# Macaron transformer block: expert feed-forward, causal linear attention, expert feed-forward

A Trainium2 kernel in raw Bass, and a series of changes to it. Each change is traced through the code, then its result is given.

The kernel keeps 8192 tokens in SBUF as 16 groups of 512 and runs a half-weighted top-2 mixture-of-experts layer, linear attention, and the expert layer again. Five hand-written engine streams cooperate: SP and Pool move rows, PE multiplies split fp16 high and low parts, ACT evaluates functions and evacuates PSUM, and DVE does routing and elementwise work. Routed rows are scattered to DRAM by expert, then read back as 72 blocks of 256 rows through the double-buffered `xe`, `eT`, `eh32`, `ehT` and `ey`. The second routing pass is interleaved with attention, Pool, ACT, PE and DVE each handling groups m, m + 1 and m + 2 in one iteration. Counting semaphores with explicit totals order the engines, and `drain` orders dependent instructions on one engine.

## The inputs

The reference program's inputs, by name, type and shape:

~~~text
L0_attn_x: float32 [32, 256, 128]
L0_attn_W_attn: float32 [128, 384]
L0_attn_b_attn: float32 [384]
L0_attn_W_proj: float32 [128, 128]
L0_attn_b_proj: float32 [128]
L0_ffn_gate_w: float32 [128, 8]
L0_ffn_Wg: float32 [8, 128, 352]
L0_ffn_Wu: float32 [8, 128, 352]
L0_ffn_Wd: float32 [8, 352, 128]
L0_ffn_Sg: float32 [128, 176]
L0_ffn_Su: float32 [128, 176]
L0_ffn_Sd: float32 [176, 128]
~~~

## The kernel

This version passes the check below. Parts that the changes do not touch are left out, as marked.

~~~python
from contextlib import ExitStack
import concourse.bass as bass
from concourse import mybir
F32, F16, I32, U32 = mybir.dt.float32, mybir.dt.float16, mybir.dt.int32, mybir.dt.uint32
ALU = mybir.AluOpType
ACT = mybir.ActivationFunctionType
AX = mybir.AxisListType
P = 128
D = 128
E = 8
K = 2
FI = 352
FS = 176
B, S = 32, 256
T = B * S
TILE = P
NJ = 4
GT = NJ * TILE
NG = T // GT
HEADS, HD = 16, 8
BLK = 256
HALVES = BLK // P
NBLK = T * K // BLK + E
NC = 3
FP = NC * P
SC = 2
UNITS = SC * 2
SW = FS // SC
REGION = T + BLK
ROWS = E * REGION + E * BLK
WORDS = 130
NOTOK = float(1 << 20)
SX, SWT, SH, SY, SBIAS = 10, 8, 2, 4, 10
EPS_LN, EPS_DEN = 1e-5, 1e-6
VD = HD + 1
KVW = HEADS * HD * VD
PHASES = 5
def macaron(nc, x, w_attn, b_attn, w_proj, b_proj, gate_w, wg, wu, wd, sg, su, sd, out):
    ctx = ExitStack()
    with ctx:
        def sb(name, shape, dt=F32):
            return ctx.enter_context(nc.sbuf_tensor(name, shape, dt))
        def ps(name, shape, dt=F32):
            return ctx.enter_context(nc.psum_tensor(name, shape, dt))
        def sem(name):
            return ctx.enter_context(nc.semaphore(name))
        routed = nc.dram_tensor("routed_rows", (ROWS, WORDS), F32).ap()
        result = nc.dram_tensor("expert_results", (K * T, D), F32).ap()
        X = sb("X", [P, T // P * D])
        PR = sb("PR", [P, NG * NJ * K])
        WG = sb("WG", [P, 2, E * FP], F16)
        WU = sb("WU", [P, 2, E * FP], F16)
        WD = sb("WD", [P, 2, E * NC * D], F16)
        GW = sb("GW", [P, 2, E], F16)
        SGW = sb("SGW", [P, 2, FS], F16)
        SUW = sb("SUW", [P, 2, FS], F16)
        SDW = sb("SDW", [P, 2, SC * D], F16)
        AW = sb("AW", [P, 2, 3 * D], F16)
        PW = sb("PW", [P, 2, D], F16)
        WSIZE = E * NC * D
# ... lines 61 to 63 left out
        def reused(pattern, **sizes):
            n, at = 1, taken[0]
            for size in sizes.values():
                n *= size
            taken[0] += n
            return space[:, at:at + n].rearrange(pattern, **sizes)
# ... lines 70 to 124 left out
        eh32 = [sb(f"eh32{u}", [P, NC * BLK]) for u in range(2)]
        ehT = [sb(f"ehT{u}", [P, 2, NC, BLK], F16) for u in range(2)]
        ey = [sb(f"ey{u}", [P, HALVES, D]) for u in range(2)]
        second = sb("second", [P, HALVES])
        places = sb("places", [P, NBLK * HALVES], U32)
        eidx = [sb(f"eidx{u}", [P, HALVES], U32) for u in range(2)]
        Y = [reused("p (k j d) -> p k j d", k=K, j=NJ, d=D) for u in range(2)]
        xa = sb("xa", [P, 2, NJ, D], F16)
        xaT = sb("xaT", [P, 2, GT], F16)
        relu = reused("p (q a d) -> p q a d", q=2, a=2, d=2 * D)
        expo = sb("expo", [P, 2, 2, 2 * D])
        qk = sb("qk", [P, 2, 2, 2 * D])
        val = sb("val", [P, 2, 2, HEADS, VD])
        kv = reused("p (q a w) -> p q a w", q=2, a=2, w=KVW)
        prod = sb("prod", [P, 2, KVW])
        num = reused("p (j h v) -> p j h v", j=NJ, h=HEADS, v=VD)
        rden = sb("rden", [P, NJ, HEADS])
        y32 = reused("p (j d) -> p j d", j=NJ, d=D)
        ya = sb("ya", [P, 2, NJ, D], F16)
        yaT = sb("yaT", [P, 2, GT], F16)
        is_row = sb("is_row", [P, 2])
        f_state = [0]
        PSUM = ps("PSUM", [P, 8 * 512])
        def bank(n, m=1):
            return PSUM[:, 512 * n:512 * (n + m)]
        PT = bank(0).bitcast(F16)
        PL = bank(1)
        PG = [bank(2), bank(3)]
        PO = bank(4)
        KV0 = (3 * 512 - KVW) // 2
        PKV = bank(5, 3)[:, KV0:KV0 + KVW]
        PE_T = bank(7).bitcast(F16)
        PE_Y = bank(6)
# ... lines 158 to 166 left out
        s_scat = [sem("s_scat0"), sem("s_scat1")]
        s_base, s_pad, s_tab = sem("s_base"), sem("s_pad"), sem("s_tab")
        s_xe = [sem("s_xe0"), sem("s_xe1")]
        s_et, s_eT, s_egu, s_esil, s_eh32, s_ehi, s_eh, s_ey, s_eyb, s_eidx = (
            sem("s_et"), sem("s_eT"), sem("s_egu"), sem("s_esil"), sem("s_eh32"), sem("s_ehi"), sem("s_eh"),
            sem("s_ey"), sem("s_eyb"), sem("s_eidx"))
        s_res = [sem("s_res0"), sem("s_res1")]
        s_Y = [sem("s_Y0"), sem("s_Y1")]
        s_comb, s_weighed, s_dev = sem("s_comb"), sem("s_weighed"), sem("s_dev")
# ... lines 176 to 180 left out
        s_out = sem("s_out")
        def wait(eng, s, v):
            if not isinstance(v, int) or v > 0:
                eng.wait_ge(s, v)
        def phase_end(eng, n):
            eng.drain().then_inc(s_phase, 1)
            eng.wait_ge(s_phase, PHASES * n)
# ... lines 188 to 205 left out
        def SLOT(n, u):
            first = f_state[0] == 0
            return u if first else 0
        def cols(n, width, at=0, size=None):
            return bass.ds(n * width + at, width if size is None else size)
        def X3(n):
            return X[:, cols(n, GT)].rearrange("p (j d) -> p j d", j=NJ)
        block = ctx.enter_context(nc.Block())
        @block.sync
        def _(sp):
            def tokens(ap, g):
                return ap[g * GT:(g + 1) * GT, :].rearrange("(j p) d -> p j d", p=P)
            sp.dma_start(X3(0), tokens(x, 0)).then_inc(s_x0, 16)
            sp.dma_start(X3(1), tokens(x, 1)).then_inc(s_x0, 16)
            o = 0
            for w, n in ((gate_w, E), (sg, FS), (su, FS), (w_attn, 3 * D), (w_proj, D)):
                sp.dma_start(small_w[:, o:o + n], w).then_inc(s_load0, 16)
                o += n
            for c in range(SC):
                sp.dma_start(small_w[0:SW, o:o + D], sd[c * SW:(c + 1) * SW, :]).then_inc(s_load0, 16)
                o += D
            sp.wait_ge(s_zero, 1)
            for r in range(2):
                sp.dma_start(bias_f[r:r + 1, 0:3 * D], b_attn.rearrange("(a n) -> a n", a=1)).then_inc(s_load0, 16)
                sp.dma_start(bias_f[r:r + 1, 3 * D:4 * D], b_proj.rearrange("(a n) -> a n", a=1)).then_inc(s_load0, 16)
            for g in range(2, NG):
                sp.dma_start(X3(g), tokens(x, g)).then_inc(s_x1, 16)
            for n, w in enumerate((wg, wu)):
                sp.dma_start(expert_w[n][:, 0:E * FI].rearrange("p (e i) -> p e i", e=E),
# ... lines 235 to 240 left out
            def pads(f):
                wait(sp, s_base, f + 1)
                for e in range(E):
                    at = sp.value_load(base_i[0:1, e:e + 1], min_val=e * REGION, max_val=e * REGION + T)
                    sp.dma_start(routed[bass.ds(at, BLK), :].rearrange("(h p) w -> p h w", p=P),
                                 pad_rows[:, :, :]).then_inc(s_pad, 16)
                sp.wait_ge(s_pad, 16 * (E * (f + 2)))
            def load_block(f):
                def step(n, u):
                    m = n - f * NBLK
                    wait(sp, s_eT, n - 1)
                    at = sp.value_load(row_i[0:1, bass.ds(m, 1)], min_val=0, max_val=ROWS - BLK)
                    sp.dma_start(xe[u][:, :, :], routed[bass.ds(at, BLK), :].rearrange("(h p) w -> p h w", p=P)
                                 ).then_inc(s_xe[u], 16)
                return step
            def load_results(n, u):
                wait(sp, s_comb, n - 1)
                for k in range(K):
                    g = n % NG if isinstance(n, int) else n - n_off[0]
                    sp.dma_start(Y[u][:, k, :, :],
                                 result[bass.ds(g * GT + k * T, GT), :].rearrange("(j p) d -> p j d", p=P)
                                 ).then_inc(s_Y[u], 16)
            sp.wait_ge(s_const, 1)
            for e in range(E):
                sp.dma_start(routed[E * REGION + e * BLK:E * REGION + (e + 1) * BLK, :].rearrange("(h p) w -> p h w", p=P),
# ... lines 266 to 275 left out
            def store(n, u):
                g = n - NG
                sp.wait_ge(s_comb, n + 1)
                sp.dma_start(out[bass.ds(g * GT, GT), :].rearrange("(j p) d -> p j d", p=P), X3(g)).then_inc(s_out, 16)
            load_results(NG, 0)
            load_results(NG + 1, 1)
# ... lines 282 to 285 left out
            for u in range(2):
                store(2 * NG - 2 + u, u)
            sp.wait_ge(s_out, 16 * NG)
        @block.gpsimd
        def _(pool):
# ... lines 291 to 325 left out
            def scatter(n, u):
# ... lines 327 to 332 left out
                for k in range(K):
                    for j in range(NJ):
                        pool.indirect_dma_start(routed, bass.IndirectOffsetOnAxis(ap=idx[u][:, k, j:j + 1], axis=0),
                                                row[u][:, j, :], None).then_inc(s_scat[u], 16)
            def results(n, u):
                wait(pool, s_res[u], (n - u) * (16 * HALVES // 2))
                pool.wait_ge(s_eyb, n + 1)
                pool.tensor_copy(eidx[u][:, :], places[:, cols(n - f_now[0] * NBLK, HALVES)])
                pool.drain()
                for h in range(HALVES):
                    pool.indirect_dma_start(result, bass.IndirectOffsetOnAxis(ap=eidx[u][:, h:h + 1], axis=0),
                                            ey[u][:, h, :], None, bounds_check=K * T - 1, oob_is_err=False
                                            ).then_inc(s_res[u], 16)
            def low(n, dst, slot, high, s_high, s_low):
                pool.wait_ge(s_high, n + 1)
                pool.tensor_tensor(dst, xn[:, slot, :, :], high, ALU.subtract).then_inc(s_low, 1)
            def outer(m, q, a):
                pool.wait_ge(s_phi, m * 2 + (q + 1))
                k4 = qk[:, q, a, D:2 * D].rearrange("p (h i j) -> p h i j", h=HEADS, j=1).to_broadcast([P, HEADS, HD, VD])
                v4 = val[:, q, a, :, :].rearrange("p h (i j) -> p h i j", i=1).to_broadcast([P, HEADS, HD, VD])
                pool.tensor_tensor(kv[:, q, a, :].rearrange("p (h i j) -> p h i j", h=HEADS, i=HD), k4, v4, ALU.mult
                                   ).then_inc(s_kv, 1)
            def combine(g, u):
                pool.wait_ge(s_weighed, g + 1)
                for k in range(K):
                    pool.tensor_tensor(X3(g), X3(g), Y[u][:, k, :, :], ALU.add)
                    last = pool.drain()
                last.then_inc(s_comb, 1)
            def row_low(n, u):
                low(n, row[u][:, :, D // 2:D].bitcast(F16), SLOT(n, u), row[u][:, :, 0:D // 2].bitcast(F16), s_hi, s_lo)
            f_now = [0]
            for f in range(2):
                f_now[0] = f_state[0] = f
                if f == 0:
                    def step(n, u):
                        if not isinstance(n, int) or n < NG - 1:
                            row_low(n + 1, 1 - u)
                        scatter(n, u)
                    row_low(0, 0)
                    pairs(pool, 0, NG, step)
                else:
                    def step(m, u, route, attend, ready):
                        if attend:
                            outer(m + 1, 1, 0)
                        if route:
                            row_low(m + NG, u)
                        if attend:
                            outer(m + 1, 1, 1)
                        if ready:
                            low(m + 2, xa[:, 1, :, :], 1, xa[:, 0, :, :], s_ahi, s_alo)
                            if not (isinstance(m, int) and m == NG - 3):
                                combine(m + 3, 1 - u)
                            outer(m + 2, 0, 0)
                            outer(m + 2, 0, 1)
                        if route:
                            scatter(m + NG, u)
                    for q in range(2):
# ... lines 390 to 396 left out
                for u in range(2):
                    pool.wait_ge(s_res[u], 16 * HALVES * NBLK // 2 * (f + 1))
                phase_end(pool, 2 * f + 2)
        @block.scalar
        def _(act):
# ... lines 402 to 412 left out
            def expert_weights(n):
                act.wait_ge(s_wload[n], 16 if n < 2 else 16 * NC)
                if n < 2:
                    W = (WG, WU)[n]
# ... lines 417 to 429 left out
            def high(n, u, g):
                act.wait_ge(s_dev, n - u + 2 if f_state[0] == 0 else g + (NG + 3))
                wait(act, s_scat[u], (n - u) * (16 * K * NJ // 2))
                normalize(SLOT(n, u), g)
                act.activation(row[u][:, :, 0:D // 2].bitcast(F16), xn[:, SLOT(n, u), :, :], ACT.Copy).then_inc(s_hi, 1)
            def evacuate(n, u):
                act.wait_ge(s_pt, n + 1)
                act.activation(xT[u][:, :, :], PT[:, :].rearrange("p (a t) -> p a t", a=2), ACT.Copy).then_inc(s_xT, 1)
            def shared_silu(n, c, h):
                act.wait_ge(s_sgu, n * UNITS + (c * 2 + h + 1))
                act.activation(ssil[:, c, h * GT // 2:(h + 1) * GT // 2], PG[h][0:SW, 0:GT // 2], ACT.Silu,
                               scale=2.0 ** -(SX + SWT)).then_inc(s_ssil, 1)
            def shared_high(n):
                act.wait_ge(s_sh32, n * UNITS + UNITS)
                wait(act, s_so, n)
                act.activation(shT[:, 0, :, :], sh32[:, :, :], ACT.Copy).then_inc(s_shhi, 1)
            def tanh(n):
                act.wait_ge(s_vtop, n + 1)
                act.activation(th[:, :], vtop[:, 0, :], ACT.Tanh, scale=0.5 * 2.0 ** -(SX + SWT)).then_inc(s_th, 1)
            def norm_high(m):
                act.wait_ge(s_dev, m + (NG + 1))
                normalize(1, m)
                act.activation(xa[:, 0, :, :], xn[:, 1, :, :], ACT.Copy).then_inc(s_ahi, 1)
            def norm_evacuate(m):
                act.wait_ge(s_at, m + 1)
                act.activation(xaT[:, :, :], PT[:, :].rearrange("p (a t) -> p a t", a=2), ACT.Copy).then_inc(s_aT, 1)
            def features(m, q, a):
                act.wait_ge(s_qkv, m * NJ + (2 * q + a + 1))
                z = PG[a]
                act.activation(relu[:, q, a, :], z[:, 0:2 * D], ACT.Relu, scale=2.0 ** -(SX + SWT))
                act.activation(expo[:, q, a, :], z[:, 0:2 * D], ACT.Exp, scale=2.0 ** -(SX + SWT))
                act.activation(val[:, q, a, :, 0:HD], z[:, 2 * D:3 * D].rearrange("p (h j) -> p h j", h=HEADS), ACT.Copy,
                               scale=2.0 ** -(SX + SWT)).then_inc(s_qkvb, 1)
            def weigh(g, u):
                act.wait_ge(s_Y[u], (g - u) * (16 * K // 2) + 16 * K)
                for k in range(K):
                    for j in range(NJ):
                        last = act.activation(Y[u][:, k, j, :], Y[u][:, k, j, :], ACT.Copy,
                                              scale=PR[:, cols(g, NJ * K, j * K + k, 1)])
                last.then_inc(s_weighed, 1)
            def y_high(m):
                act.wait_ge(s_y32, m + 1)
                act.activation(ya[:, 0, :, :], y32[:, :, :], ACT.Copy, scale=float(2 ** SY)).then_inc(s_yhi, 1)
            def y_evacuate(m):
                act.wait_ge(s_yt, m + 1)
                act.activation(yaT[:, :, :], PT[:, :].rearrange("p (a t) -> p a t", a=2), ACT.Copy).then_inc(s_yT, 1)
            def silu(n, u):
                act.wait_ge(s_egu, n + 1)
                act.activation(esil[u][:, :], PSUM[:, 1536 * u:1536 * u + 768], ACT.Silu,
                               scale=2.0 ** -(SX + SWT)).then_inc(s_esil, 1)
            def hi(n, u):
                act.wait_ge(s_eh32, n + 1)
                act.activation(ehT[u][:, 0, :, :], eh32[u][:, :].rearrange("p (c t) -> p c t", c=NC), ACT.Copy
                               ).then_inc(s_ehi, 1)
            def results(n, u):
                act.wait_ge(s_ey, n + 1)
                wait(act, s_res[u], res_value(n, u))
                act.activation(ey[u][:, :, :], PE_Y[:, 0:BLK].rearrange("p (h d) -> p h d", h=HALVES), ACT.Copy,
                               scale=0.5 * 2.0 ** -(SH + SWT)).then_inc(s_eyb, 1)
            def res_value(n, u):
                return (n - u) * (16 * HALVES // 2)
            def experts(f):
                n0, n1 = f * NBLK, (f + 1) * NBLK
                def step(n, u):
                    silu(n, u)
                    hi(n - 1, 1 - u)
                    results(n - 2, u)
                silu(n0, 0)
                silu(n0 + 1, 1)
                hi(n0, 0)
                with act.Fori(0, (NBLK - 2) // 2) as i:
                    step(i * 2 + (n0 + 2), 0)
                    step(i * 2 + (n0 + 3), 1)
                hi(n1 - 1, 1)
                results(n1 - 2, 0)
                results(n1 - 1, 1)
# ... lines 506 to 520 left out
            def streams(m, u, route, attend, ready):
                n = m + NG
                if route:
                    high(n, u, m)
                if ready:
                    norm_high(m + 2)
                if route:
                    evacuate(n, u)
                if ready:
                    norm_evacuate(m + 2)
                    if not (isinstance(m, int) and m == NG - 3):
                        weigh(m + 3, 1 - u)
                    for q in range(2):
                        for a in range(2):
                            features(m + 2, q, a)
                if attend:
                    y_high(m + 1)
                if route:
                    tanh(n)
                    for h in range(2):
                        shared_silu(n, 0, h)
                if attend:
                    y_evacuate(m + 1)
                if route:
                    for h in range(2):
                        shared_silu(n, 1, h)
                    shared_high(n)
            f_state[0] = 0
            high(0, 0, 0)
            evacuate(0, 0)
# ... lines 551 to 561 left out
        def _(pe):
            def product(dst, a, b, start=True, stop=True):
                pe.matmul(dst, a[0], b[0], start=start, stop=False)
                pe.matmul(dst, a[0], b[1], start=False, stop=False)
                return pe.matmul(dst, a[1], b[0], start=False, stop=stop)
            def transpose_group(src, s):
                for part in range(2):
                    for j in range(NJ):
                        mm = pe.transpose(PT[:, part * GT + j * P:part * GT + (j + 1) * P], src(part, j), ident[:, :])
                mm.then_inc(s, 1)
            def transposes(n, u, m=None):
                pe.wait_ge(s_lo, n + 1)
                if m is None:
                    wait(pe, s_xT, n)
                else:
                    pe.wait_ge(s_yT, m + 1)
                transpose_group(lambda part, j: row[u][:, j, part * D // 2:(part + 1) * D // 2].bitcast(F16), s_pt)
            def logits(n, u):
# ... lines 580 to 584 left out
                mm.then_inc(s_lg, 1)
            def gate_up(n, u, c, h, last=False):
                i = c * 2 + h
                if c == 1 or f_state[0] == 0 or last:
                    wait(pe, s_sh32, n * UNITS + (i - 1))
                w = slice(c * SW, (c + 1) * SW)
                t = slice(h * GT // 2, (h + 1) * GT // 2)
                xh = [xT[u][:, a, t] for a in range(2)]
                product(PG[h][0:SW, 0:GT // 2], [SGW[:, 0, w], SGW[:, 1, w]], xh)
                product(PG[h][0:SW, GT // 2:GT], [SUW[:, 0, w], SUW[:, 1, w]], xh).then_inc(s_sgu, 1)
            def positions(n):
                pe.wait_ge(s_chosen, n + 1)
                pos = PL[:, 64:64 + (NJ + 1) * E]
                ch = chosen[:, :, :].rearrange("p j e -> p (j e)")
                pe.matmul(pos[:, 0:NJ * E], before[:, :], ch, start=True, stop=False, skip_group_check=True)
                for d in range(1, NJ + 1):
                    mm = pe.matmul(pos[:, d * E:(NJ + 1) * E], ones16[:, :], ch[:, 0:(NJ + 1 - d) * E], start=False,
                                   stop=(d == NJ), skip_group_check=True)
                mm.then_inc(s_pos, 1)
            def down(n, m=None):
                pe.wait_ge(s_sh, n + 1)
                if m is None:
                    wait(pe, s_sdone, n)
                else:
                    pe.wait_ge(s_adone, m + 1)
                for j in range(NJ):
                    t = slice(j * P, (j + 1) * P)
                    for c in range(SC):
                        h = slice(c * D, (c + 1) * D)
                        mm = product(PO[:, j * D:(j + 1) * D], [shT[:, 0, c, t], shT[:, 1, c, t]],
                                     [SDW[0:SW, 0, h], SDW[0:SW, 1, h]], start=(c == 0), stop=(c == SC - 1))
                mm.then_inc(s_so, 1)
# ... lines 617 to 621 left out
            def qkv_products(m, q, a):
                j = 2 * q + a
                if q == 0:
# ... lines 625 to 627 left out
                    else:
                        wait(pe, s_qkvb, m * NJ)
                else:
                    pe.wait_ge(s_qkvb, m * NJ + (a + 1))
                t = slice(j * P, (j + 1) * P)
                pe.matmul(PG[a][:, 0:3 * D], rows_a[:, :], bias[:, 0:3 * D], start=True, stop=False)
                product(PG[a][:, 0:3 * D], [xaT[:, 0, t], xaT[:, 1, t]], [AW[:, 0, :], AW[:, 1, :]], start=False
                        ).then_inc(s_qkv, 1)
            def running_sums(m, q, a):
                j = 2 * q + a
                pe.wait_ge(s_kv, m * NJ + (j + 1))
                wait(pe, s_cumu, m * NJ + j)
                for lo, hi in ((0, 512 - KV0), (512 - KV0, 1024 - KV0), (1024 - KV0, KVW)):
                    mm = pe.matmul(PKV[:, lo:hi], upto[:, :], kv[:, q, a, lo:hi], start=True, stop=(a == 0))
                    if a:
                        mm = pe.matmul(PKV[:, lo:hi], ones32[:, :], kv[:, q, 0, lo:hi], start=False, stop=True)
                mm.then_inc(s_cum, 1)
            def y_transposes(m, ready):
                pe.wait_ge(s_ylo, m + 1)
                if ready:
                    pe.wait_ge(s_aT, m + 2)
                transpose_group(lambda part, j: ya[:, part, j, :], s_yt)
            def project(m):
                pe.wait_ge(s_yT, m + 1)
                if not isinstance(m, int) or m > 1:
                    pe.wait_ge(s_sdone, m + (NG - 1))
                for j in range(NJ):
                    t = slice(j * P, (j + 1) * P)
                    pe.matmul(PO[:, j * D:(j + 1) * D], rows_p[:, :], bias[:, 3 * D:4 * D], start=True, stop=False)
                    mm = product(PO[:, j * D:(j + 1) * D], [yaT[:, 0, t], yaT[:, 1, t]], [PW[:, 0, :], PW[:, 1, :]],
                                 start=False)
                mm.then_inc(s_ao, 1)
            def block_transposes(n, u):
                pe.wait_ge(s_xe[u], (n - u) * 8 + 16)
                wait(pe, s_eT, n)
                for part in range(2):
                    for h in range(HALVES):
                        at = part * BLK + h * P
                        mm = pe.transpose(PE_T[:, at:at + P],
                                          xe[u][:, h, part * D // 2:(part + 1) * D // 2].bitcast(F16), ident[:, :])
                mm.then_inc(s_et, 1)
            def block_gate_up(n, u, m):
                e = pe.value_load(exp_i[0:1, bass.ds(m, 1)], min_val=0, max_val=E - 1)
                pe.wait_ge(s_eT, n + 1)
                wait(pe, s_eh32, n - 1)
                for W, o in ((WG, 0), (WU, NC * BLK)):
                    for c in range(NC):
                        w = [W[:, a, bass.ds(e * FP + c * P, P)] for a in range(2)]
                        at = 1536 * u + o + c * BLK
                        mm = product(PSUM[:, at:at + BLK], w, [eT[u][:, 0, :], eT[u][:, 1, :]])
                mm.then_inc(s_egu, 1)
            def block_down(n, u, m):
                e = pe.value_load(exp_i[0:1, bass.ds(m, 1)], min_val=0, max_val=E - 1)
                pe.wait_ge(s_eh, n + 1)
                wait(pe, s_eyb, n)
                for h in range(HALVES):
                    t = slice(h * P, (h + 1) * P)
                    for c in range(NC):
                        w = [WD[:, a, bass.ds(e * (NC * D) + c * D, D)] for a in range(2)]
                        mm = product(PE_Y[:, h * D:(h + 1) * D], [ehT[u][:, 0, c, t], ehT[u][:, 1, c, t]], w,
                                     start=(c == 0), stop=(c == NC - 1))
                mm.then_inc(s_ey, 1)
            def experts(f):
                n0, n1 = f * NBLK, (f + 1) * NBLK
                def step(n, u, down=True, ahead=True):
                    block_gate_up(n, u, n - n0)
                    if ahead:
                        block_transposes(n + 1, 1 - u)
                    if down:
                        block_down(n - 2, u, n - n0 - 2)
                block_transposes(n0, 0)
                step(n0, 0, down=False)
                step(n0 + 1, 1, down=False)
                with pe.Fori(0, (NBLK - 4) // 2) as i:
                    step(i * 2 + (n0 + 2), 0)
                    step(i * 2 + (n0 + 3), 1)
                step(n1 - 2, 0)
                step(n1 - 1, 1, ahead=False)
                block_down(n1 - 2, 0, NBLK - 2)
                block_down(n1 - 1, 1, NBLK - 1)
            pe.wait_ge(s_const2, 1)
            pe.wait_ge(s_wprep, 2)
            def first_ffn(n, u):
# ... lines 711 to 718 left out
            def streams(m, u, route, attend, ready):
                n = m + NG
                if attend:
                    running_sums(m + 1, 0, 1)
                    running_sums(m + 1, 1, 0)
                if route:
                    transposes(n, u, m)
                if ready:
                    attention_transposes(m + 2)
                if route:
                    logits(n, u)
                if attend:
                    running_sums(m + 1, 1, 1)
                if route:
                    positions(n)
                if ready:
                    for q in range(2):
                        for a in range(2):
                            qkv_products(m + 2, q, a)
                if route:
                    if ready:
                        pe.wait_ge(s_qkvb, (m + 2) * NJ + NJ)
                    for h in range(2):
                        gate_up(n, u, 0, h, last=not ready)
                if attend:
                    y_transposes(m + 1, ready)
                if route:
                    for h in range(2):
                        gate_up(n, u, 1, h)
                if attend:
                    project(m + 1)
                if ready:
                    running_sums(m + 2, 0, 0)
                if route:
                    down(n, m + 1 if attend else m)
            f_state[0] = 0
            transposes(0, 0)
            pairs(pe, 0, NG, first_ffn)
# ... lines 757 to 765 left out
        def _(dve):
            def low(dst, src, high, scale):
                return dve.scalar_tensor_tensor(out=dst, in0=src, scalar=float(2 ** scale), in1=high,
                                                op0=ALU.mult, op1=ALU.subtract)
# ... lines 770 to 788 left out
            def expert_weights(n):
                dve.wait_ge(s_whi, n + 2)
                if n < 2:
                    W = (WG, WU)[n]
# ... lines 793 to 798 left out
            def moments(slot, g):
# ... lines 800 to 803 left out
                for j in range(NJ):
                    dve.bn_aggr(mv[:, slot, j, :], stats[:, slot, j, :])
            def deviations(count):
                v, y, a = var[:, :, :], rstd[:, :, :], newton[:, :, :]
                dve.drain()
# ... lines 809 to 823 left out
            def choose(n, u, g):
                dve.wait_ge(s_lg, n + 1)
                dve.tensor_copy(lg[:, :, :], PL[:, 0:NJ * E].rearrange("p (j e) -> p j e", j=NJ))
                dve.drain()
                mine = lg[:, :, :].rearrange("p j (e f) -> p j e f", f=1).to_broadcast([P, NJ, E, E])
                theirs = lg[:, :, :].rearrange("p j (f e) -> p j f e", f=1).to_broadcast([P, NJ, E, E])
                dve.tensor_tensor(better[:, :, :, :], theirs, mine, ALU.is_gt)
                dve.tensor_tensor(equal[:, :, :, :], theirs, mine, ALU.is_equal)
                dve.drain()
                dve.tensor_tensor(equal[:, :, :, :], equal[:, :, :, :], lower[:, :, :, :], ALU.mult)
                dve.drain()
                dve.tensor_tensor(better[:, :, :, :], better[:, :, :, :], equal[:, :, :, :], ALU.add)
                dve.drain()
                dve.tensor_reduce(rank[:, :, :], better[:, :, :, :], AX.X, ALU.add)
                dve.drain()
                dve.tensor_scalar(chosen[:, :, :], rank[:, :, :], float(K), None, ALU.is_lt).then_inc(s_chosen, 1)
                for k in range(K):
                    dve.tensor_scalar(pick[:, k, :, :], rank[:, :, :], float(k), None, ALU.is_equal)
                dve.drain()
                lk = lg[:, :, :].rearrange("p (k j) e -> p k j e", k=1).to_broadcast([P, K, NJ, E])
                dve.tensor_tensor(pk[:, :, :, :], pick[:, :, :, :], lk, ALU.mult)
                dve.tensor_tensor(posb[:, :, :], pick[:, 0, :, :], expert_no[:, :, :], ALU.mult)
                dve.drain()
                dve.tensor_reduce(vtop[:, :, :], pk[:, :, :, :], AX.X, ALU.add)
                dve.tensor_reduce(row[u][:, :, WORDS - 1], posb[:, :, :], AX.X, ALU.add)
                if not isinstance(n, int) or n >= 2:
                    dve.tensor_scalar(row[u][:, :, WORDS - 2], row[u][:, :, WORDS - 2], float(2 * GT), None, ALU.add)
                dve.drain()
                dve.tensor_tensor(vtop[:, 0, :], vtop[:, 0, :], vtop[:, 1, :], ALU.subtract).then_inc(s_vtop, 1)
            def place(n, u, g):
                dve.wait_ge(s_pos, n + 1)
                pos = PL[:, 64:64 + (NJ + 1) * E].rearrange("p (j e) -> p j e", j=NJ + 1)
                bj = base[:, :].rearrange("p (j e) -> p j e", j=1).to_broadcast([P, NJ, E])
                dve.tensor_tensor(posb[:, :, :], pos[:, 0:NJ, :], bj, ALU.add)
                dve.drain()
                dve.tensor_tensor(base[:, :], base[:, :], pos[:, NJ, :], ALU.add)
                pb = posb[:, :, :].rearrange("p (k j) e -> p k j e", k=1).to_broadcast([P, K, NJ, E])
                dve.tensor_tensor(pk[:, :, :, :], pick[:, :, :, :], pb, ALU.mult)
                dve.drain()
                dve.tensor_reduce(dstf[u][:, :, :], pk[:, :, :, :], AX.X, ALU.add).then_inc(s_route, 1)
                dve.wait_ge(s_th, n + 1)
                pr = PR[:, cols(g, NJ * K)].rearrange("p (j k) -> p j k", k=K)
                for k in range(K):
                    dve.tensor_scalar(pr[:, :, k], th[:, :], 0.5 - k, 0.5, ALU.mult, ALU.add)
            def shared(n, c, h):
                dve.wait_ge(s_ssil, n * UNITS + (c * 2 + h + 1))
                t = slice(h * GT // 2, (h + 1) * GT // 2)
                dve.scalar_tensor_tensor(out=sh32[:, c, t], in0=PG[h][0:SW, GT // 2:GT], scalar=2.0 ** (SH - SX - SWT),
                                         in1=ssil[:, c, t], op0=ALU.mult, op1=ALU.mult).then_inc(s_sh32, 1)
            def shared_low(n):
                dve.wait_ge(s_shhi, n + 1)
                low(shT[:, 1, :, :], sh32[:, :, :], shT[:, 0, :, :], 0).then_inc(s_sh, 1)
            def shared_add(n, g):
                dve.wait_ge(s_so, n + 1)
                xg = X[:, cols(g, GT)]
                dve.scalar_tensor_tensor(out=xg, in0=PO[:, :], scalar=0.5 * 2.0 ** -(SH + SWT), in1=xg,
                                         op0=ALU.mult, op1=ALU.add).then_inc(s_sdone, 1)
            def tables(f):
                dve.drain()
                dve.tensor_copy(base_i[:, :], base[:, :]).then_inc(s_base, 1)
# ... lines 884 to 919 left out
            def block_mult(n, u):
                dve.wait_ge(s_esil, n + 1)
                at = 1536 * u + NC * BLK
                dve.scalar_tensor_tensor(out=eh32[u][:, :], in0=PSUM[:, at:at + NC * BLK], scalar=2.0 ** (SH - SX - SWT),
                                         in1=esil[u][:, :], op0=ALU.mult, op1=ALU.mult).then_inc(s_eh32, 1)
            def block_in(n, u, m):
                dve.wait_ge(s_et, n + 1)
                dve.tensor_scalar(second[:, :], xe[u][:, :, WORDS - 1], eb[:, bass.ds(m, 1)], float(T),
                                  ALU.not_equal, ALU.mult)
                dve.drain()
                dve.tensor_tensor(places[:, cols(m, HALVES)], second[:, :], xe[u][:, :, WORDS - 2], ALU.add)
                dve.tensor_copy(eT[u][:, :, :], PE_T[:, 0:2 * BLK].rearrange("p (a t) -> p a t", a=2)).then_inc(s_eT, 1)
            def block_low(n, u):
                dve.wait_ge(s_ehi, n + 1)
                low(ehT[u][:, 1, :, :], eh32[u][:, :].rearrange("p (c t) -> p c t", c=NC), ehT[u][:, 0, :, :], 0
                    ).then_inc(s_eh, 1)
            def experts(f):
                n0, n1 = f * NBLK, (f + 1) * NBLK
                def step(n, u, ahead=True):
                    if ahead:
                        block_in(n + 1, 1 - u, n + 1 - n0)
                    block_low(n - 1, 1 - u)
                    block_mult(n, u)
                block_in(n0, 0, 0)
                block_in(n0 + 1, 1, 1)
                block_mult(n0, 0)
                block_in(n0 + 2, 0, 2)
                block_low(n0, 0)
                block_mult(n0 + 1, 1)
                with dve.Fori(0, (NBLK - 4) // 2) as i:
                    step(i * 2 + (n0 + 2), 0)
                    step(i * 2 + (n0 + 3), 1)
                step(n1 - 2, 0)
                step(n1 - 1, 1, ahead=False)
                block_low(n1 - 1, 1)
            def combine(n, u, g):
                dve.wait_ge(s_Y[u], (n - u) * (16 * K // 2) + 16 * K)
                xs = X3(g)
                for k in range(K):
                    for j in range(NJ):
                        dve.scalar_tensor_tensor(out=xs[:, j, :], in0=Y[u][:, k, j, :],
                                                 scalar=PR[:, cols(g, NJ * K, j * K + k, 1)], in1=xs[:, j, :],
                                                 op0=ALU.mult, op1=ALU.add)
                    if k == 0:
                        dve.drain()
                dve.drain().then_inc(s_comb, 1)
            def features(m, q):
                dve.wait_ge(s_qkvb, m * NJ + (2 * q + 2))
                dve.scalar_tensor_tensor(out=qk[:, q, :, :], in0=expo[:, q, :, :], scalar=1.0, in1=relu[:, q, :, :],
                                         op0=ALU.min, op1=ALU.add).then_inc(s_phi, 1)
            def attend(m, q, a):
                j = 2 * q + a
                dve.wait_ge(s_cum, m * NJ + (j + 1))
                q4 = qk[:, q, a, 0:D].rearrange("p (h i j) -> p h i j", h=HEADS, j=1).to_broadcast([P, HEADS, HD, VD])
                dve.tensor_tensor(prod[:, a, :].rearrange("p (h i j) -> p h i j", h=HEADS, i=HD),
                                  PKV[:, :].rearrange("p (h i j) -> p h i j", h=HEADS, i=HD), q4, ALU.mult).then_inc(s_cumu, 1)
                dve.drain()
                dve.tensor_reduce(num[:, j, :, :], prod[:, a, :].rearrange("p (h i j) -> p h j i", h=HEADS, i=HD),
                                  AX.X, ALU.add)
            def divide(m):
                dve.drain()
                dve.tensor_scalar(rden[:, :, :], num[:, :, :, HD], EPS_DEN, None, ALU.add)
                dve.drain()
                dve.reciprocal(rden[:, :, :], rden[:, :, :])
                dve.drain()
                dve.tensor_tensor(y32[:, :, :].rearrange("p j (h i) -> p j h i", h=HEADS), num[:, :, :, 0:HD],
                                  rden[:, :, :].rearrange("p j (h i) -> p j h i", i=1).to_broadcast([P, NJ, HEADS, HD]),
                                  ALU.mult).then_inc(s_y32, 1)
            def y_low(m):
                dve.wait_ge(s_yhi, m + 1)
                low(ya[:, 1, :, :], y32[:, :, :], ya[:, 0, :, :], SY).then_inc(s_ylo, 1)
            def attention_add(m):
                dve.wait_ge(s_ao, m + 1)
                xg = X[:, cols(m, GT)]
                dve.scalar_tensor_tensor(out=xg, in0=PO[:, :], scalar=2.0 ** -(SY + SWT), in1=xg, op0=ALU.mult,
                                         op1=ALU.add).then_inc(s_adone, 1)
                dve.drain()
            dve.tensor_copy(base[:, :], region0[:, :])
# ... lines 998 to 1026 left out
            phase_end(dve, 2)
            def streams(m, u, route, attending, ready):
                n = m + NG
                if route:
                    moments(0, m)
                if ready:
                    dve.wait_ge(s_comb, m + 3)
                    moments(1, m + 2)
                deviations(1)
                if attending:
                    attend(m + 1, 0, 1)
                    attend(m + 1, 1, 0)
                if route:
                    choose(n, u, m)
                if attending:
                    attend(m + 1, 1, 1)
                    divide(m + 1)
                if ready:
                    features(m + 2, 0)
                    features(m + 2, 1)
                if route:
                    place(n, u, m)
                if attending:
                    y_low(m + 1)
                if route:
                    for c in range(SC):
                        for h in range(2):
                            shared(n, c, h)
                if attending:
                    attention_add(m + 1)
                if route:
                    shared_low(n)
                if ready:
                    attend(m + 2, 0, 0)
                if route:
                    shared_add(n, m)
            f_state[0] = 1
            for u in range(2):
                dve.tensor_scalar(row[u][:, :, WORDS - 2], row[u][:, :, WORDS - 2], float(-T), None, ALU.add)
            streams_of(dve, streams)
# ... lines 1067 to 1071 left out
_INS = ['L0_attn_x', 'L0_attn_W_attn', 'L0_attn_b_attn', 'L0_attn_W_proj', 'L0_attn_b_proj', 'L0_ffn_gate_w',
        'L0_ffn_Wg', 'L0_ffn_Wu', 'L0_ffn_Wd', 'L0_ffn_Sg', 'L0_ffn_Su', 'L0_ffn_Sd']
def kernel(**inputs):
# ... lines 1075 to 1080 left out
    for name in _INS:
# ... lines 1082 to 1085 left out
        args.append(nc.dram_tensor(f"in_{name}_dram", a.shape, _mybir.dt.from_np(a.dtype), kind="ExternalInput").ap())
    args.append(nc.dram_tensor("out_0_dram", (T, D), _mybir.dt.float32, kind="ExternalOutput").ap())
# ... lines 1088 to 1091 left out
~~~

## The check

Each version is built for the chip and then run in the instruction-level simulator with its race detector on. The run must end, and the outputs must be finite and agree with the reference within bounds. A version can fail by a data race (a PSUM bank conflict among them), a semaphore race, a deadlock, NaN or inf, wrong values, a read of memory that it has not written, or a refusal by the build. The simulator fills memory that was never written with NaN and refuses most reads of bytes that still belong to an earlier tile.

## Change 1, to the kernel above

~~~diff
--- before.py
+++ after.py
@@ -373,6 +373,8 @@
                 else:
                     def step(m, u, route, attend, ready):
                         if attend:
+                            outer(m + 1, 0, 0)
+                            outer(m + 1, 0, 1)
                             outer(m + 1, 1, 0)
                         if route:
                             row_low(m + NG, u)
@@ -380,10 +382,8 @@
                             outer(m + 1, 1, 1)
                         if ready:
                             low(m + 2, xa[:, 1, :, :], 1, xa[:, 0, :, :], s_ahi, s_alo)
-                            if not (isinstance(m, int) and m == NG - 3):
-                                combine(m + 3, 1 - u)
-                            outer(m + 2, 0, 0)
-                            outer(m + 2, 0, 1)
+                        if ready and not (isinstance(m, int) and m == NG - 3):
+                            combine(m + 3, 1 - u)
                         if route:
                             scatter(m + NG, u)
                     for q in range(2):
@@ -528,23 +528,22 @@
                     evacuate(n, u)
                 if ready:
                     norm_evacuate(m + 2)
-                    if not (isinstance(m, int) and m == NG - 3):
-                        weigh(m + 3, 1 - u)
                     for q in range(2):
                         for a in range(2):
                             features(m + 2, q, a)
+                if route:
+                    for c in range(SC):
+                        for h in range(2):
+                            shared_silu(n, c, h)
+                        if c == 0:
+                            tanh(n)
+                if ready and not (isinstance(m, int) and m == NG - 3):
+                    weigh(m + 3, 1 - u)
+                if route:
+                    shared_high(n)
                 if attend:
                     y_high(m + 1)
-                if route:
-                    tanh(n)
-                    for h in range(2):
-                        shared_silu(n, 0, h)
-                if attend:
                     y_evacuate(m + 1)
-                if route:
-                    for h in range(2):
-                        shared_silu(n, 1, h)
-                    shared_high(n)
             f_state[0] = 0
             high(0, 0, 0)
             evacuate(0, 0)
@@ -642,15 +641,14 @@
                     if a:
                         mm = pe.matmul(PKV[:, lo:hi], ones32[:, :], kv[:, q, 0, lo:hi], start=False, stop=True)
                 mm.then_inc(s_cum, 1)
-            def y_transposes(m, ready):
+            def project(m, ready):
                 pe.wait_ge(s_ylo, m + 1)
                 if ready:
                     pe.wait_ge(s_aT, m + 2)
                 transpose_group(lambda part, j: ya[:, part, j, :], s_yt)
-            def project(m):
                 pe.wait_ge(s_yT, m + 1)
-                if not isinstance(m, int) or m > 1:
-                    pe.wait_ge(s_sdone, m + (NG - 1))
+                if not isinstance(m, int) or m > 0:
+                    pe.wait_ge(s_sdone, m + NG)
                 for j in range(NJ):
                     t = slice(j * P, (j + 1) * P)
                     pe.matmul(PO[:, j * D:(j + 1) * D], rows_p[:, :], bias[:, 3 * D:4 * D], start=True, stop=False)
@@ -719,8 +717,8 @@
             def streams(m, u, route, attend, ready):
                 n = m + NG
                 if attend:
+                    running_sums(m + 1, 0, 0)
                     running_sums(m + 1, 0, 1)
-                    running_sums(m + 1, 1, 0)
                 if route:
                     transposes(n, u, m)
                 if ready:
@@ -728,29 +726,25 @@
                 if route:
                     logits(n, u)
                 if attend:
-                    running_sums(m + 1, 1, 1)
-                if route:
-                    positions(n)
+                    running_sums(m + 1, 1, 0)
                 if ready:
                     for q in range(2):
                         for a in range(2):
                             qkv_products(m + 2, q, a)
                 if route:
+                    positions(n)
                     if ready:
                         pe.wait_ge(s_qkvb, (m + 2) * NJ + NJ)
                     for h in range(2):
                         gate_up(n, u, 0, h, last=not ready)
                 if attend:
-                    y_transposes(m + 1, ready)
+                    running_sums(m + 1, 1, 1)
                 if route:
                     for h in range(2):
                         gate_up(n, u, 1, h)
+                    down(n, m)
                 if attend:
-                    project(m + 1)
-                if ready:
-                    running_sums(m + 2, 0, 0)
-                if route:
-                    down(n, m + 1 if attend else m)
+                    project(m + 1, ready)
             f_state[0] = 0
             transposes(0, 0)
             pairs(pe, 0, NG, first_ffn)
@@ -1027,6 +1021,8 @@
             phase_end(dve, 2)
             def streams(m, u, route, attending, ready):
                 n = m + NG
+                if attending:
+                    attend(m + 1, 0, 0)
                 if route:
                     moments(0, m)
                 if ready:
@@ -1038,28 +1034,25 @@
                     attend(m + 1, 1, 0)
                 if route:
                     choose(n, u, m)
+                    place(n, u, m)
                 if attending:
                     attend(m + 1, 1, 1)
                     divide(m + 1)
-                if ready:
-                    features(m + 2, 0)
-                    features(m + 2, 1)
-                if route:
-                    place(n, u, m)
-                if attending:
-                    y_low(m + 1)
                 if route:
                     for c in range(SC):
                         for h in range(2):
                             shared(n, c, h)
                 if attending:
-                    attention_add(m + 1)
+                    y_low(m + 1)
                 if route:
                     shared_low(n)
                 if ready:
-                    attend(m + 2, 0, 0)
+                    features(m + 2, 0)
+                    features(m + 2, 1)
                 if route:
                     shared_add(n, m)
+                if attending:
+                    attention_add(m + 1)
             f_state[0] = 1
             for u in range(2):
                 dve.tensor_scalar(row[u][:, :, WORDS - 2], row[u][:, :, WORDS - 2], float(-T), None, ALU.add)
~~~

The change reorders the second phase's streams on Pool, ACT, PE and DVE, and merges y_transposes into project, which now follows down. Two things are to be checked: whether place's waits on s_pos and s_th can be met by work not queued behind DVE's later shared calls, and whether val, relu and expo are free when ACT's features(m + 2) overwrites them before running_sums(m + 1, 1, 1).

`place(n, u, m)` waits on `s_pos`. PE's `positions(n)` needs `s_chosen`, given by `choose` just before, and stands behind `running_sums(m + 1, 1, 0)`, which needs `s_cumu` from the earlier `attend(m + 1, 0, 1)`, and behind `qkv_products(m + 2)`, which ACT's `features` release. For `s_th`, `tanh(n)` stands behind `shared_silu(n, 0, h)`, fed by `gate_up(n, u, 0, h)`, whose largest `s_sh32` count is `n * UNITS`: the preceding group's calls. Neither wait needs a `shared(n, c, h)`.

ACT's `features(m + 2, q, a)` waits on `s_qkv`, given behind `running_sums(m + 1, 1, 0)`. That needs `s_kv` at (m + 1) * 4 + 3, so three outer products of group m + 1 are done; the third waited for `s_phi` at (m + 1) * 2 + 2, so DVE has finished with `relu` and `expo`.

The last reader of `val`, `outer(m + 1, 1, 1)`, precedes `low(m + 2, ...)` on Pool, and the `xaT[:, 1, t]` being multiplied descends from that low half. The Trainium skill's page "GPSIMD Engine Reference" has each core finish its share before starting the next instruction, so `val` is free.

Verdict: it passes the check.

Result: the version passed the check.

## Change 2, to the kernel above

This one passes the check and is taken as given; a later change starts from it.

~~~diff
--- before.py
+++ after.py
@@ -666,8 +666,11 @@
                         mm = pe.transpose(PE_T[:, at:at + P],
                                           xe[u][:, h, part * D // 2:(part + 1) * D // 2].bitcast(F16), ident[:, :])
                 mm.then_inc(s_et, 1)
-            def block_gate_up(n, u, m):
-                e = pe.value_load(exp_i[0:1, bass.ds(m, 1)], min_val=0, max_val=E - 1)
+            def experts_of(m, count):
+                return nc.values_load_multi_w_load_instructions(exp_i[0:1, bass.ds(m, count)], engines=[pe.engine],
+                                                                min_val=0, max_val=E - 1,
+                                                                skip_runtime_bounds_check_because="tables() clamps them")[1]
+            def block_gate_up(n, u, e):
                 pe.wait_ge(s_eT, n + 1)
                 wait(pe, s_eh32, n - 1)
                 for W, o in ((WG, 0), (WU, NC * BLK)):
@@ -676,8 +679,7 @@
                         at = 1536 * u + o + c * BLK
                         mm = product(PSUM[:, at:at + BLK], w, [eT[u][:, 0, :], eT[u][:, 1, :]])
                 mm.then_inc(s_egu, 1)
-            def block_down(n, u, m):
-                e = pe.value_load(exp_i[0:1, bass.ds(m, 1)], min_val=0, max_val=E - 1)
+            def block_down(n, u, e):
                 pe.wait_ge(s_eh, n + 1)
                 wait(pe, s_eyb, n)
                 for h in range(HALVES):
@@ -689,22 +691,25 @@
                 mm.then_inc(s_ey, 1)
             def experts(f):
                 n0, n1 = f * NBLK, (f + 1) * NBLK
-                def step(n, u, down=True, ahead=True):
-                    block_gate_up(n, u, n - n0)
+                def step(n, u, e, e_down=None, ahead=True):
+                    block_gate_up(n, u, e)
                     if ahead:
                         block_transposes(n + 1, 1 - u)
-                    if down:
-                        block_down(n - 2, u, n - n0 - 2)
+                    if e_down is not None:
+                        block_down(n - 2, u, e_down)
+                e = experts_of(0, 2)
                 block_transposes(n0, 0)
-                step(n0, 0, down=False)
-                step(n0 + 1, 1, down=False)
-                with pe.Fori(0, (NBLK - 4) // 2) as i:
-                    step(i * 2 + (n0 + 2), 0)
-                    step(i * 2 + (n0 + 3), 1)
-                step(n1 - 2, 0)
-                step(n1 - 1, 1, ahead=False)
-                block_down(n1 - 2, 0, NBLK - 2)
-                block_down(n1 - 1, 1, NBLK - 1)
+                step(n0, 0, e[0])
+                step(n0 + 1, 1, e[1])
+                with pe.Fori(0, (NBLK - 4) // 4) as i:
+                    e = experts_of(i * 4, 6)
+                    for b in range(4):
+                        step(i * 4 + (n0 + 2 + b), b % 2, e[b + 2], e[b])
+                e = experts_of(NBLK - 4, 4)
+                step(n1 - 2, 0, e[2], e[0])
+                step(n1 - 1, 1, e[3], e[1], ahead=False)
+                block_down(n1 - 2, 0, e[2])
+                block_down(n1 - 1, 1, e[3])
             pe.wait_ge(s_const2, 1)
             pe.wait_ge(s_wprep, 2)
             def first_ffn(n, u):
~~~

## Change 3, on top of change 2

~~~diff
--- before.py
+++ after.py
@@ -125,7 +125,7 @@
         eh32 = [sb(f"eh32{u}", [P, NC * BLK]) for u in range(2)]
         ehT = [sb(f"ehT{u}", [P, 2, NC, BLK], F16) for u in range(2)]
         ey = [sb(f"ey{u}", [P, HALVES, D]) for u in range(2)]
-        second = sb("second", [P, HALVES])
+        second = sb("second", [P, 2, HALVES])
         places = sb("places", [P, NBLK * HALVES], U32)
         eidx = [sb(f"eidx{u}", [P, HALVES], U32) for u in range(2)]
         Y = [reused("p (k j d) -> p k j d", k=K, j=NJ, d=D) for u in range(2)]
@@ -167,9 +167,9 @@
         s_scat = [sem("s_scat0"), sem("s_scat1")]
         s_base, s_pad, s_tab = sem("s_base"), sem("s_pad"), sem("s_tab")
         s_xe = [sem("s_xe0"), sem("s_xe1")]
-        s_et, s_eT, s_egu, s_esil, s_eh32, s_ehi, s_eh, s_ey, s_eyb, s_eidx = (
+        s_et, s_eT, s_egu, s_esil, s_eh32, s_ehi, s_eh, s_ey, s_eyb, s_placed = (
             sem("s_et"), sem("s_eT"), sem("s_egu"), sem("s_esil"), sem("s_eh32"), sem("s_ehi"), sem("s_eh"),
-            sem("s_ey"), sem("s_eyb"), sem("s_eidx"))
+            sem("s_ey"), sem("s_eyb"), sem("s_placed"))
         s_res = [sem("s_res0"), sem("s_res1")]
         s_Y = [sem("s_Y0"), sem("s_Y1")]
         s_comb, s_weighed, s_dev = sem("s_comb"), sem("s_weighed"), sem("s_dev")
@@ -249,6 +249,7 @@
                 def step(n, u):
                     m = n - f * NBLK
                     wait(sp, s_eT, n - 1)
+                    wait(sp, s_placed, n - 1)
                     at = sp.value_load(row_i[0:1, bass.ds(m, 1)], min_val=0, max_val=ROWS - BLK)
                     sp.dma_start(xe[u][:, :, :], routed[bass.ds(at, BLK), :].rearrange("(h p) w -> p h w", p=P)
                                  ).then_inc(s_xe[u], 16)
@@ -692,9 +693,9 @@
             def experts(f):
                 n0, n1 = f * NBLK, (f + 1) * NBLK
                 def step(n, u, e, e_down=None, ahead=True):
-                    block_gate_up(n, u, e)
                     if ahead:
                         block_transposes(n + 1, 1 - u)
+                    block_gate_up(n, u, e)
                     if e_down is not None:
                         block_down(n - 2, u, e_down)
                 e = experts_of(0, 2)
@@ -929,11 +930,11 @@
                                          in1=esil[u][:, :], op0=ALU.mult, op1=ALU.mult).then_inc(s_eh32, 1)
             def block_in(n, u, m):
                 dve.wait_ge(s_et, n + 1)
-                dve.tensor_scalar(second[:, :], xe[u][:, :, WORDS - 1], eb[:, bass.ds(m, 1)], float(T),
+                dve.tensor_copy(eT[u][:, :, :], PE_T[:, 0:2 * BLK].rearrange("p (a t) -> p a t", a=2)).then_inc(s_eT, 1)
+                dve.tensor_scalar(second[:, u, :], xe[u][:, :, WORDS - 1], eb[:, bass.ds(m, 1)], float(T),
                                   ALU.not_equal, ALU.mult)
                 dve.drain()
-                dve.tensor_tensor(places[:, cols(m, HALVES)], second[:, :], xe[u][:, :, WORDS - 2], ALU.add)
-                dve.tensor_copy(eT[u][:, :, :], PE_T[:, 0:2 * BLK].rearrange("p (a t) -> p a t", a=2)).then_inc(s_eT, 1)
+                dve.tensor_tensor(places[:, cols(m, HALVES)], second[:, u, :], xe[u][:, :, WORDS - 2], ALU.add).then_inc(s_placed, 1)
             def block_low(n, u):
                 dve.wait_ge(s_ehi, n + 1)
                 low(ehT[u][:, 1, :, :], eh32[u][:, :].rearrange("p (c t) -> p c t", c=NC), ehT[u][:, 0, :, :], 0
~~~

The change issues block_transposes(n + 1) before block_gate_up(n), moves block_in's eT copy ahead of its places work, splits second by u, and makes load_block wait on s_placed. Two things are to be checked: whether eT[1 - u] is rewritten only after block_gate_up(n - 1) has read it, and whether xe[u] is refilled only after block_in's last read of it.

The copy in `block_in(n + 1)` writes `eT[1 - u]` once `s_et` is at n + 2, which `block_transposes(n + 1)` gives in PE's step n. The buffer's last reader, `block_gate_up(n - 1)`, was issued in step n - 1, and the Trainium skill's page "TensorE: Matmul & The Clock Gate" has matmuls complete in program order. The rewrite follows the read. The moved transposes wait for `s_eT` at n + 1, block n's copy, and for `xe` of block n + 1, whose load waits for block n - 1's counts; neither needs `block_gate_up(n)`, so no circle forms.

`load_block` for block n refills `xe[u]`, last filled for block n - 2. PE's transposes of n - 2 precede `s_et`, hence that block's copy. DVE reads column `WORDS - 1`, drains, then reads `WORDS - 2` in the `tensor_tensor` that increments `s_placed` to n - 1. SP waits for exactly n - 1 on both semaphores, so no read is left.

`second[:, u, :]` is rewritten two blocks later, past the intervening block's `dve.drain()`.

Verdict: it passes the check.

Result: the version passed the check.

## Change 4, on top of change 1

~~~diff
--- before.py
+++ after.py
@@ -136,10 +136,10 @@
         qk = sb("qk", [P, 2, 2, 2 * D])
         val = sb("val", [P, 2, 2, HEADS, VD])
         kv = reused("p (q a w) -> p q a w", q=2, a=2, w=KVW)
-        prod = sb("prod", [P, 2, KVW])
-        num = reused("p (j h v) -> p j h v", j=NJ, h=HEADS, v=VD)
+        prod = sb("prod", [P, KVW])
+        num = sb("num", [P, NJ, HEADS, VD])
         rden = sb("rden", [P, NJ, HEADS])
-        y32 = reused("p (j d) -> p j d", j=NJ, d=D)
+        y32 = sb("y32", [P, NJ, D])
         ya = sb("ya", [P, 2, NJ, D], F16)
         yaT = sb("yaT", [P, 2, GT], F16)
         is_row = sb("is_row", [P, 2])
@@ -965,10 +965,10 @@
                 j = 2 * q + a
                 dve.wait_ge(s_cum, m * NJ + (j + 1))
                 q4 = qk[:, q, a, 0:D].rearrange("p (h i j) -> p h i j", h=HEADS, j=1).to_broadcast([P, HEADS, HD, VD])
-                dve.tensor_tensor(prod[:, a, :].rearrange("p (h i j) -> p h i j", h=HEADS, i=HD),
+                dve.tensor_tensor(prod[:, :].rearrange("p (h i j) -> p h i j", h=HEADS, i=HD),
                                   PKV[:, :].rearrange("p (h i j) -> p h i j", h=HEADS, i=HD), q4, ALU.mult).then_inc(s_cumu, 1)
                 dve.drain()
-                dve.tensor_reduce(num[:, j, :, :], prod[:, a, :].rearrange("p (h i j) -> p h j i", h=HEADS, i=HD),
+                dve.tensor_reduce(num[:, j, :, :], prod[:, :].rearrange("p (h i j) -> p h j i", h=HEADS, i=HD),
                                   AX.X, ALU.add)
             def divide(m):
                 dve.drain()
~~~

The change reduces prod to one buffer shared by both values of a, and gives num and y32 their own SBUF tensors instead of slices of the reused space. Two things are to be checked: whether each attend's multiply overwrites prod only after the preceding tensor_reduce has read it, and whether the resized prod, num and y32 fit in SBUF beside the other tensors.

Each `attend` writes `prod` in its multiply, increments `s_cumu` there, drains, and reads `prod` in a `tensor_reduce` that carries no increment and has no drain after it. The next multiply waits on `s_cum`, which `running_sums` gives after `wait(pe, s_cumu, m * NJ + j)`. That chain orders multiply after multiply and leaves out the reduce between them.

In DVE's `streams`, `attend(m + 1, 0, 0)` and `attend(m + 1, 0, 1)` are parted by `deviations(1)`, which holds a `dve.drain()`. `attend(m + 1, 0, 1)` and `attend(m + 1, 1, 0)` are adjacent. With `a` gone from the index, the reduce for j = 1 reads the same 1152 words that the multiply for j = 2 overwrites. For group 0 that multiply waits for `s_cum` at 3, which follows `s_cumu` at 2, raised before the reduce for j = 1 began.

Space is no obstacle: `prod` falls from 9216 to 4608 bytes per partition, while `num` takes 2304 and `y32` 2048, a net saving of 256. The unordered overwrite of `prod` is a data race.

Verdict: it fails with a data race.

Result: the version failed with a data race.

~~~text
RaceCondition: Single-core race (core 0)
WRITE(prod) without proper synchronization with prior op READ(prod) which is DVE instruction #1114, but this WRITE is only synchronized with DVE instructions through #1113.
Prior Instruction I-6739 : DVE TensorReduce out=[dt.float32@num_set+144:[[576, 128], [1, 144]]] in=[dt.float32@prod_set:[[1152, 128], [72, 16], [1, 9], [9, 8]]] op=AluOpType.add axis=AxisListType.X 
Current Instruction I-6741 : DVE TensorTensor wait:S[s_cum]>=3 out=[dt.float32@prod_set:[[1152, 128], [1, 1152]]] in=[dt.float32@PSUM_set+2752:[[4096, 128], [1, 1152]], dt.float32@qk_set+512:[[1024, 128], [1, 128], [0, 9]]] op=AluOpType.mult  update:S[s_cumu]++1
~~~
